# A change to a kernel

A Trainium2 kernel in raw Bass. Each change is traced through the code before it is run; then its result is given, and at the end why.

## The inputs

From the reference program:

~~~python
kernel_name = 'mk_seq_postln_d1_jaxref_r8_f0b7d1'
~~~

The reference program's inputs, by name, type and shape:

~~~text
L0_attn_w: float32 [16, 256, 128]
L0_attn_Wq: float32 [128, 128]
L0_attn_Wk: float32 [128, 128]
L0_attn_Wv: float32 [128, 128]
L0_attn_Wr: float32 [128, 128]
L0_attn_u_bias: float32 [16, 8]
L0_attn_v_bias: float32 [16, 8]
L0_ffn_Wg: float32 [128, 8]
L0_ffn_bg: float32 [8]
L0_ffn_W1: float32 [8, 128, 512]
L0_ffn_b1: float32 [8, 512]
L0_ffn_W2: float32 [8, 512, 128]
L0_ffn_b2: float32 [8, 128]
~~~

## The kernel

This version passes the check below. Parts that the changes do not touch are left out, as marked.

~~~python
from contextlib import ExitStack
import numpy as np
import concourse.bass as bass
from concourse import mybir
F32 = mybir.dt.float32
F32R = mybir.dt.float32r
ALU = mybir.AluOpType
ACT = mybir.ActivationFunctionType
AX = mybir.AxisListType
P = 128
B, L, D = 16, 256, 128
H = 16
DH = D // H
E, F = 8, 512
FC = F // P
TOK = B * L
SCALE = 1.0 / float(np.sqrt(np.float32(DH)))
EPS = 1e-5
NHI = 8
HALF = 2
LO = 16
SHIFT = HALF * LO
NREL = L + SHIFT
REL_PAD = 2 * L
GB = 2
GS = 2 * GB
NG = B // GB
STEP_TILES = 4
UNIT_STEPS = LO // STEP_TILES
PAIR = 2
PAIRS = H // PAIR
PAIR_UNITS = PAIR * HALF
PAIR_STEPS = PAIR_UNITS * UNIT_STEPS
STEPS = PAIRS * PAIR_STEPS
VG = 4
VQ = B // VG
VE = DH + 1
VW = 32
PV_LAG = UNIT_STEPS + 1
OUT_LAG = PV_LAG + UNIT_STEPS
TAIL = PV_LAG + 1
EARLY = B - 2 * GB
TILES = TOK // P
CHUNK = 512
CHUNKS = TOK // CHUNK
CT = CHUNK // P
HN = E * FC
def attention_moe_kernel(nc, w_tok, wT, WqT, WkT, WvT, WrT, u_bias, v_bias, sin_low, sin_up, ident_in, order_in,
                         Wg, bg, W1, b1T, W2, b2, out):
    with ExitStack() as whole:
        def sem(name):
            return whole.enter_context(nc.semaphore(name))
        def alloc(stack, name, shape, dt=F32):
            return stack.enter_context(nc.sbuf_tensor(name, shape, dt))
        def psum(stack, name, shape):
            return stack.enter_context(nc.psum_tensor(name, shape, F32))
        q_rel_dram = nc.dram_tensor("q_rel_dram", [D, HALF, NHI, 2, B, 2, LO], F32).ap()
        q_key_dram = nc.dram_tensor("q_key_dram", [D, HALF, B, NHI, 2, LO], F32).ap()
        key_dram = nc.dram_tensor("key_dram", [D, B, 2 * L], F32).ap()
        rel_table = nc.dram_tensor("rel_dram", [D, 2, 2, REL_PAD], F32)
        rel_dram = rel_table.ap()
        rel_windows = bass.AP(rel_table, 0, [[DH * 4 * REL_PAD, H], [SHIFT, NHI], [REL_PAD, DH * 4], [1, NREL]])
        gate_dram = nc.dram_tensor("gate_dram", [E, TOK], F32).ap()
        attn = alloc(whole, "attn", [P, TILES, D])
        x_sb = alloc(whole, "x_sb", [P, TILES, D])
        ident = alloc(whole, "ident", [P, P])
        att = ExitStack()
        v_all = alloc(att, "v_all", [P, TILES, H, DH + 1])
        q_rel = alloc(att, "q_rel", [P, HALF, NHI, B, 2, LO], F32R)
        q_key = alloc(att, "q_key", [P, HALF, NHI, B, 2, LO], F32R)
        keys = alloc(att, "keys", [P, PAIR, 2, L], F32R)
        rel = alloc(att, "rel", [P, PAIR, 2, NREL], F32R)
        def load_content(eng, rows, half, batches, loaded):
            for b in batches:
                eng.dma_start(
                    q_key[b * DH:(b + 1) * DH, half, :, b].bitcast(F32).rearrange("p h t x -> p h (t x)"),
                    q_key_dram[rows, half, b].rearrange("d h t x -> d h (t x)")).then_inc(loaded, 16)
        bias_loaded = sem("bias_loaded")
        wq_loaded = sem("wq_loaded")
        wkv_loaded = sem("wkv_loaded")
        wr_loaded = sem("wr_loaded")
        ident_loaded = sem("ident_loaded")
        wt_loaded = [sem(f"wt_loaded{i}") for i in range(4)]
        biases_scaled = sem("biases_scaled")
        rel_done = sem("rel_done")
        rel_high = sem("rel_high")
        rel_low = sem("rel_low")
        q_done = sem("q_done")
        k_done = sem("k_done")
        v_done = sem("v_done")
        u_full = sem("u_full")
        q_full = sem("q_full")
        k_full = sem("k_full")
        v_copied = sem("v_copied")
        content_high = sem("content_high")
        content_low = sem("content_low")
        high_done = sem("high_done")
        low_done = sem("low_done")
        stored = [sem(f"stored{i}") for i in range(2)]
        q_stored = [sem(f"q_stored{i}") for i in range(2)]
        rel_stored = sem("rel_stored")
        head_loaded = [sem(f"head_loaded{i}") for i in range(PAIR)]
        q_loaded = [sem(f"q_loaded{i}") for i in range(HALF)]
        zeroed = sem("zeroed")
        first_content = sem("first_content")
        STORES = 2
        with ExitStack() as st:
            wT_sb = attn[:].rearrange("p t d -> p (t d)")
            wq_sb = alloc(st, "wq_sb", [P, D])
            wk_sb = alloc(st, "wk_sb", [P, D])
            wv_sb = alloc(st, "wv_sb", [P, D])
            wr_sb = alloc(st, "wr_sb", [P, D])
            sins = alloc(st, "sins", [P, 2, REL_PAD])
            bias = alloc(st, "bias", [P, 4])
            rel_stage = alloc(st, "rel_stage", [P, 2, 2, REL_PAD], F32R)
            full_v = alloc(st, "full_v", [P, 2, GB, L + SHIFT])
            full_u = alloc(st, "full_u", [P, 2, GB, L])
            full_k = alloc(st, "full_k", [P, 2, GB, L])
            stage_rel = alloc(st, "stage_rel", [P, 2, HALF, NHI, 2, GS, 2, LO], F32R)
            stage_q = alloc(st, "stage_q", [P, 2, HALF, GB, NHI, 2, LO], F32R)
            stage_k = alloc(st, "stage_k", [P, 2, GB, 2, L], F32R)
            rel_ps = psum(st, "rel_ps", [P, 2, REL_PAD])
            q_ps = psum(st, "q_ps", [P, 2, CHUNK])
            k_ps = psum(st, "k_ps", [P, 2, CHUNK])
            v_ps = psum(st, "v_ps", [P, 2, CT, D])
            block = st.enter_context(nc.Block())
            def rel_view(slot, up, half):
                start = half * LO + up
                return full_v[:, slot, :, start:start + L].rearrange("p b (h x) -> p h b x", x=SHIFT)[:, :, :, 0:LO]
            def stage_view(c, up, half, part):
                place = (c % 2) * GB
                return stage_rel[:, (c // 2) % 2, half, :, up, place:place + GB, part, :]
            def key_view(slot, half):
                return full_u[:, slot].rearrange("p b (h a l) -> p b h a l", h=NHI, a=HALF)[:, :, :, half, :]
            @block.sync
            def _(sp):
                def load_tokens(c):
                    part = slice(c * 1024, (c + 1) * 1024)
                    sp.dma_start(wT_sb[:, part], wT[:, part]).then_inc(wt_loaded[c], 16)
                sp.dma_start(wq_sb[:], WqT).then_inc(wq_loaded, 16)
                load_tokens(0)
                sp.dma_start(bias[:, 0:1], u_bias).then_inc(bias_loaded, 16)
                sp.dma_start(bias[:, 1:2], v_bias).then_inc(bias_loaded, 16)
                sp.dma_start(wk_sb[:], WkT).then_inc(wkv_loaded, 16)
                sp.dma_start(wv_sb[:], WvT).then_inc(wkv_loaded, 16)
                load_tokens(1)
                sp.dma_start(wr_sb[:], WrT).then_inc(wr_loaded, 16)
                sp.dma_start(sins[:, 0, :], sin_low).then_inc(wr_loaded, 16)
                sp.dma_start(sins[:, 1, :], sin_up).then_inc(wr_loaded, 16)
                load_tokens(2)
                load_tokens(3)
                sp.dma_start(ident[:], ident_in).then_inc(ident_loaded, 16)
                for c in range(NG):
                    slot = c % 2
                    sp.wait_ge(content_high, c + 1)
                    sp.wait_ge(content_low, c + 1)
                    sp.dma_start(
                        q_key_dram[:, :, c * GB:(c + 1) * GB].rearrange("p a b h t x -> p a (b h t x)"),
                        stage_q[:, slot].bitcast(F32).rearrange("p a b h t x -> p a (b h t x)")).then_inc(
                            stored[slot], 16)
                    sp.dma_start(
                        key_dram[:, c * GB:(c + 1) * GB, :].rearrange("p b x -> p (b x)"),
                        stage_k[:, slot].bitcast(F32).rearrange("p b l x -> p (b l x)")).then_inc(stored[slot], 16)
                    if c == 1:
                        sp.wait_ge(rel_low, 1)
                        sp.dma_start(rel_dram.rearrange("p a b x -> p (a b x)"),
                                     rel_stage[:].bitcast(F32).rearrange("p a b x -> p (a b x)")).then_inc(
                                         rel_stored, 16)
                    if c % 2 == 1:
                        sp.wait_ge(high_done, c + 1)
                        sp.wait_ge(low_done, c + 1)
                        first = (c - 1) * GB
                        sp.dma_start(
                            q_rel_dram[:, :, :, :, first:first + GS].rearrange("p a h u b t x -> p (a h u) (b t x)"),
                            stage_rel[:, (c // 2) % 2].bitcast(F32).rearrange(
                                "p a h u b t x -> p (a h u) (b t x)")).then_inc(q_stored[(c // 2) % 2], 16)
                sp.wait_ge(rel_stored, 16)
                sp.dma_start(rel[:, 0].bitcast(F32).rearrange("p a x -> p (a x)"),
                             rel_windows[0]).then_inc(head_loaded[0], 16)
                for slot in range(2):
                    sp.wait_ge(stored[slot], 16 * STORES * (NG // 2))
                    sp.wait_ge(q_stored[slot], 16 * (NG // 4))
                sp.wait_ge(ident_loaded, 16)
            @block.tensor
            def _(pe):
                pe.wait_ge(wq_loaded, 16)
                for c in range(NG):
                    slot = c % 2
                    if c % 2 == 0:
                        pe.wait_ge(wt_loaded[c // 2], 16)
                    cols = wT_sb[:, c * CHUNK:(c + 1) * CHUNK]
                    if c >= 2:
                        pe.wait_ge(q_full, c - 1)
                    nc.tensor.matmul(q_ps[:, slot, :], wq_sb[:], cols, start=True, stop=True).then_inc(q_done, 1)
                    if c == 0:
                        pe.wait_ge(wkv_loaded, 16 * 2)
                    if c >= 2:
                        pe.wait_ge(k_full, c - 1)
                    nc.tensor.matmul(k_ps[:, slot, :], wk_sb[:], cols, start=True, stop=True).then_inc(k_done, 1)
                    if c >= 2:
                        pe.wait_ge(v_copied, c - 1)
                    for t in range(CT):
                        last = nc.tensor.matmul(v_ps[:, slot, t, :], cols[:, t * P:(t + 1) * P], wv_sb[:],
                                                start=True, stop=True)
                    last.then_inc(v_done, 1)
                    if c == 1:
                        pe.wait_ge(wr_loaded, 16 * 3)
                        for up in range(2):
                            last = nc.tensor.matmul(rel_ps[:, up, :], wr_sb[:], sins[:, up, :], start=True, stop=True)
                        last.then_inc(rel_done, 1)
            @block.scalar
            def _(act):
                act.wait_ge(biases_scaled, 1)
                for c in range(NG):
                    slot = c % 2
                    if c >= 2:
                        act.wait_ge(low_done, c - 1)
                        act.wait_ge(stored[slot], 16 * STORES * (c // 2))
                    if c >= 4:
                        act.wait_ge(q_stored[(c // 2) % 2], 16 * (c // 4))
                    act.wait_ge(q_done, c + 1)
                    src = q_ps[:, slot, :].rearrange("p (b i) -> p b i", b=GB)
                    nc.scalar.activation(full_u[:, slot], src, ACT.Identity, bias=bias[:, 2:3],
                                         scale=SCALE).then_inc(u_full, 1)
                    nc.scalar.activation(full_v[:, slot, :, 0:L], src, ACT.Identity,
                                         bias=bias[:, 3:4], scale=SCALE).then_inc(q_full, 1)
                    act.wait_ge(k_done, c + 1)
                    nc.scalar.copy(full_k[:, slot], k_ps[:, slot, :].rearrange("p (b i) -> p b i", b=GB)).then_inc(
                        k_full, 1)
                    act.wait_ge(u_full, c + 1)
                    for half in range(HALF):
                        nc.scalar.copy(stage_q[:, slot, half, :, :, 0, :], key_view(slot, half))
                    act.wait_ge(k_full, c + 1)
                    nc.scalar.copy(stage_k[:, slot, :, 0, :], full_k[:, slot]).then_inc(content_high, 1)
                    act.wait_ge(q_full, c + 1)
                    for up in range(2):
                        for half in range(HALF):
                            last = nc.scalar.copy(stage_view(c, up, half, 0), rel_view(slot, up, half))
                    last.then_inc(high_done, 1)
                    if c == 1:
                        act.wait_ge(rel_done, 1)
                        nc.scalar.copy(rel_stage[:, :, 0, :], rel_ps[:]).then_inc(rel_high, 1)
            @block.vector
            def _(dve):
                nc.vector.memset(full_v[:, :, :, L:L + SHIFT], 0.0)
                nc.vector.memset(v_all[:, :, :, DH:DH + 1], 1.0)
                dve.wait_ge(bias_loaded, 16 * 2)
                nc.vector.tensor_scalar(bias[:, 2:4], bias[:, 0:2], SCALE, None, ALU.mult).then_inc(biases_scaled, 1)
                for c in range(NG):
                    slot = c % 2
                    dve.wait_ge(v_done, c + 1)
                    nc.vector.tensor_copy(v_all[:, CT * c:CT * (c + 1), :, 0:DH],
                                          v_ps[:, slot].rearrange("p t (h d) -> p t h d", h=H)).then_inc(v_copied, 1)
                    dve.wait_ge(content_high, c + 1)
                    for half in range(HALF):
                        low, high = [stage_q[:, slot, half, :, :, part, :] for part in (1, 0)]
                        nc.vector.tensor_tensor(low, key_view(slot, half), high.bitcast(F32), ALU.subtract)
                    nc.vector.tensor_tensor(stage_k[:, slot, :, 1, :], full_k[:, slot],
                                            stage_k[:, slot, :, 0, :].bitcast(F32),
                                            ALU.subtract).then_inc(content_low, 1)
                    dve.wait_ge(high_done, c + 1)
                    for up in range(2):
                        for half in range(HALF):
                            low, high = [stage_view(c, up, half, part) for part in (1, 0)]
                            last = nc.vector.tensor_tensor(low, rel_view(slot, up, half), high.bitcast(F32),
                                                           ALU.subtract)
                    last.then_inc(low_done, 1)
                    if c == 1:
                        dve.wait_ge(rel_high, 1)
                        nc.vector.tensor_tensor(rel_stage[:, :, 1, :], rel_ps[:],
                                                rel_stage[:, :, 0, :].bitcast(F32),
                                                ALU.subtract).then_inc(rel_low, 1)
            @block.gpsimd
            def _(pool):
                nc.gpsimd.memset(q_rel[:].bitcast(F32), 0.0)
                nc.gpsimd.memset(q_key[:].bitcast(F32), 0.0).then_inc(zeroed, 1)
                pool.wait_ge(zeroed, 1)
                pool.wait_ge(content_high, NG)
                load_content(pool, slice(0, DH), 0, range(EARLY), first_content)
        x_loaded = sem("x_loaded")
        scores_done = sem("scores_done")
# ... lines 282 to 289 left out
        v_padded = sem("v_padded")
        v_high = sem("v_high")
        v_ready = sem("v_ready")
        turned_high = sem("turned_high")
# ... lines 294 to 296 left out
        Q_LOADED = 16 * (NHI + B)
        HEAD_LOADED = 16 * 2
        with ExitStack() as st:
            probsT = alloc(st, "probsT", [P, 2, 2, 2, NHI, B, LO], F32R)
            probs = alloc(st, "probs", [P, 2, STEP_TILES, L])
            v_head = alloc(st, "v_head", [P, PAIR, TILES, VW], F32R)
            v_full = alloc(st, "v_full", [P, TILES, VE])
            o_sb = alloc(st, "o_sb", [VG * VW, P])
            neg_max = alloc(st, "neg_max", [P, 2, STEP_TILES])
            low_sums = alloc(st, "low_sums", [P, B, VE])
            sums = alloc(st, "sums", [P, B, VE])
            recip = alloc(st, "recip", [P, B])
            s_ps = psum(st, "s_ps", [P, 2, STEP_TILES, L])
# ... lines 310 to 314 left out
            def o_bank(at):
                return o_last if at > STEPS and (at - STEPS) % 2 == 1 else o_ps
            def each_step(eng, step):
                for k in range(PAIR_STEPS):
                    step(0, k, k)
                with eng.Fori(1, PAIRS) as pair:
                    for k in range(PAIR_STEPS):
                        step(pair, k, PAIR_STEPS + k)
                for k in range(TAIL):
                    step(PAIRS, k, STEPS + k)
            def turned_views(unit, v, c):
                lo = (v % UNIT_STEPS) * STEP_TILES + 2 * c
                return [probsT[:, unit % 2, part, :, :, :, lo:lo + 2].rearrange("p j h b t -> p t j (h b)")
                        for part in range(2)]
            @block.sync
            def _(sp):
                def load_pair(pair, first):
                    for k in range(PAIR_UNITS):
                        hd = k // HALF
                        half = k % HALF
                        rows = bass.ds(pair * (PAIR * DH) + hd * DH, DH)
                        if not (first and k < 2):
                            sp.wait_ge(scores_done, pair * PAIR_STEPS + (k - 1) * UNIT_STEPS)
                        if half == 0:
                            sp.dma_start(
                                keys[:, hd].bitcast(F32).rearrange("p a x -> p (a x)"),
                                key_dram[rows].rearrange("d b x -> b d x")).then_inc(head_loaded[hd], 16)
                            if not (first and k == 0):
                                sp.dma_start(
                                    rel[:, hd].bitcast(F32).rearrange("p a x -> p (a x)"),
                                    rel_windows[bass.ds(pair * PAIR + hd, 1)].rearrange(
                                        "o g r x -> (o g) r x")).then_inc(head_loaded[hd], 16)
                        for hi in range(NHI):
                            r = (NHI - 1 - hi) * 2 * DH
                            sp.dma_start(
                                q_rel[r:r + 2 * DH, half, hi].bitcast(F32).rearrange("p b t x -> p (b t x)"),
                                q_rel_dram[rows, half, hi].rearrange("d u b t x -> d u (b t x)")).then_inc(
                                    q_loaded[half], 16)
                        if not (first and k == 0):
                            load_content(sp, rows, half, range(B), q_loaded[half])
                load_pair(0, True)
                sp.dma_start(x_sb[:], w_tok.rearrange("t p d -> p t d")).then_inc(x_loaded, 16)
                with sp.Fori(1, PAIRS) as pair:
                    load_pair(pair, False)
            @block.gpsimd
            def _(pool):
                load_content(pool, slice(0, DH), 0, range(EARLY, B), first_content)
                nc.gpsimd.memset(v_head[:].bitcast(F32), 0.0).then_inc(v_padded, 1)
                pool.wait_ge(v_padded, 1)
                def values(pair, first):
                    for hd in range(PAIR):
                        if not first:
                            pool.wait_ge(pv_done, pair * PAIR_STEPS + (hd - 1) * HALF * UNIT_STEPS)
                        if not (first and hd == 0):
                            pool.wait_ge(v_ready, pair * PAIR + hd)
                        full = v_all[:, :, bass.ds(pair * PAIR + hd, 1), :].rearrange("p t h d -> p t (h d)")
                        nc.gpsimd.tensor_copy(v_head[:, hd, :, 0:VE], full)
                        nc.gpsimd.tensor_copy(v_full[:], full).then_inc(v_high, 1)
                        pool.wait_ge(v_high, pair * PAIR + (hd + 1))
                        nc.gpsimd.tensor_tensor(v_head[:, hd, :, VE:2 * VE], v_full[:],
                                                v_head[:, hd, :, 0:VE].bitcast(F32),
                                                ALU.subtract).then_inc(v_ready, 1)
                values(0, True)
                with pool.Fori(1, PAIRS) as pair:
                    values(pair, False)
            @block.tensor
            def _(pe):
                def scores(pair, k, at):
                    unit = k // UNIT_STEPS
                    half = unit % HALF
                    hd = unit // HALF
                    if k % UNIT_STEPS == 0:
                        other_queue = 16 * B if half == 0 else 0
                        pe.wait_ge(q_loaded[half],
                                   pair * (PAIR * Q_LOADED) + ((unit // HALF + 1) * Q_LOADED - other_queue))
                        if at == 0:
                            pe.wait_ge(first_content, 16 * B)
                        if half == 0:
                            pe.wait_ge(head_loaded[hd], pair * HEAD_LOADED + HEAD_LOADED)
                    if at >= 2:
                        pe.wait_ge(exp_done, pair * PAIR_STEPS + (k - 1))
                    for t in range(STEP_TILES):
                        lo = (k % UNIT_STEPS) * STEP_TILES + t
                        start = SHIFT - 1 - (half * LO + lo)
                        q_r = [q_rel[:, half, :, :, x, lo].rearrange("p h b -> p (h b)") for x in range(2)]
                        r = [rel[:, hd, x, start:start + L] for x in range(2)]
                        q_k = [q_key[:, half, :, :, x, lo].rearrange("p h b -> p (h b)") for x in range(2)]
                        ks = [keys[:, hd, x, :] for x in range(2)]
                        o = s_ps[:, k % 2, t, :]
                        nc.tensor.matmul(o, q_r[0], r[0], start=True, stop=False)
# ... lines 405 to 410 left out
                def turn_out(pair, k, at):
                    v = k - PV_LAG - 1
                    q = v % UNIT_STEPS
                    pe.wait_ge(o_copied, pair * PAIR_STEPS + (v + 1))
                    if q == 0 and at > PV_LAG + UNIT_STEPS:
                        pe.wait_ge(summed, pair * PAIR_UNITS + v // UNIT_STEPS)
                    nc.tensor.transpose(ot_ps[:, q * VG:(q + 1) * VG, :].rearrange("p g x -> p (g x)"), o_sb[:],
                                        ident[:]).then_inc(o_turned, 1)
                def values(pair, k, at):
                    v = k - PV_LAG
                    q = v % UNIT_STEPS
                    unit = v // UNIT_STEPS
                    hd = (unit // HALF) % PAIR
                    if q == 0:
                        pe.wait_ge(turned_low, pair * (2 * PAIR_STEPS) + 2 * (v + UNIT_STEPS))
                        pe.wait_ge(v_ready, pair * PAIR + (unit // HALF + 1))
                    if PV_LAG < at <= STEPS:
                        pe.wait_ge(o_copied, pair * PAIR_STEPS + v)
                    elif at > STEPS + 1:
                        pe.wait_ge(o_copied, pair * PAIR_STEPS + (v - 1))
                    for g in range(VG):
                        b = q * VG + g
                        for n in range(4):
                            part, jh = n // 2, n % 2
                            last = nc.tensor.matmul(o_bank(at)[:, g, :], v_head[:, hd, 2 * b + jh, :],
                                                    probsT[:, unit % 2, part, jh, :, b, :], start=n == 0, stop=n == 3)
                    last.then_inc(pv_done, 1)
# ... lines 438 to 461 left out
            def _(dve):
                def low_parts(pair, k, c):
                    v = k - 1
                    dve.wait_ge(turned_high, pair * (2 * PAIR_STEPS) + (2 * v + c + 1))
                    high, low = turned_views(v // UNIT_STEPS, v, c)
                    nc.vector.tensor_tensor(low, t_ps[:, c], high.bitcast(F32), ALU.subtract).then_inc(turned_low, 1)
                def step(pair, k, at):
                    if at < STEPS:
                        dve.wait_ge(scores_done, pair * PAIR_STEPS + (k + 1))
                        nc.vector.tensor_reduce(neg_max[:, k % 2, :], s_ps[:, k % 2], axis=AX.X, op=ALU.max,
                                                negate=True).then_inc(max_done, 1)
                    if 1 <= at <= STEPS:
                        for c in range(2):
                            low_parts(pair, k, c)
                    if PV_LAG <= at < STEPS + PV_LAG:
                        v = k - PV_LAG
                        dve.wait_ge(pv_done, pair * PAIR_STEPS + (v + 1))
                        if at > PV_LAG:
                            dve.wait_ge(o_turned, pair * PAIR_STEPS + v)
                        for g in range(VG):
                            last = nc.vector.tensor_copy(o_sb[g * VW:(g + 1) * VW, :], o_bank(at)[:, g, :])
                        last.then_inc(o_copied, 1)
                    out = at >= OUT_LAG and (k - OUT_LAG) % UNIT_STEPS == 0
                    n = (k - OUT_LAG) // UNIT_STEPS
                    if out:
                        dve.wait_ge(o_turned, pair * PAIR_STEPS + (n + 1) * UNIT_STEPS)
                        nc.vector.tensor_copy(low_sums[:], ot_ps[:, :, VE:2 * VE]).then_inc(low_moved, 1)
                        dve.wait_ge(low_moved, pair * PAIR_UNITS + (n + 1))
                        nc.vector.tensor_tensor(sums[:], ot_ps[:, :, 0:VE], low_sums[:], ALU.add).then_inc(summed, 1)
                        dve.wait_ge(summed, pair * PAIR_UNITS + (n + 1))
                        nc.vector.reciprocal(recip[:], sums[:, :, DH]).then_inc(recip_done, 1)
                        dve.wait_ge(recip_done, pair * PAIR_UNITS + (n + 1))
                        head_cols = bass.ds(pair * (PAIR * DH) + (n // HALF) * DH, DH)
                        dst = attn[:].rearrange("p (b a) d -> p b a d", a=HALF)[:, :, n % HALF, head_cols]
                        nc.vector.tensor_tensor(dst, sums[:, :, 0:DH], recip[:].unsqueeze(2).to_broadcast([P, B, DH]),
                                                ALU.mult).then_inc(o_scaled, 1)
                each_step(dve, step)
            @block.scalar
            def _(act):
                def step(pair, k, at):
                    if 1 <= at <= STEPS:
                        v = k - 1
                        unit = v // UNIT_STEPS
                        for c in range(2):
                            if v % UNIT_STEPS == 0 and c == 0 and at > 2 * UNIT_STEPS:
                                act.wait_ge(pv_done, pair * PAIR_STEPS + (unit - 1) * UNIT_STEPS)
                            act.wait_ge(turned, pair * (2 * PAIR_STEPS) + (2 * v + c + 1))
                            high, low = turned_views(unit, v, c)
                            nc.scalar.copy(high, t_ps[:, c]).then_inc(turned_high, 1)
                    if at < STEPS:
                        act.wait_ge(max_done, pair * PAIR_STEPS + (k + 1))
                        if at >= 2:
                            act.wait_ge(turned, pair * (2 * PAIR_STEPS) + 2 * (k - 1))
                        for t in range(STEP_TILES):
                            last = nc.scalar.activation(probs[:, k % 2, t, :], s_ps[:, k % 2, t, :], ACT.Exp,
                                                        bias=neg_max[:, k % 2, t:t + 1], scale=1.0)
                        last.then_inc(exp_done, 1)
                each_step(act, step)
# ... lines 520 to 542 left out
        MORE = 5
# ... lines 544 to 553 left out
        HE = E // 2
        gate_sb = attn[:].rearrange("p (u e a) d -> p u e (a d)", u=2, e=HE)
        def spread_gates(sp, c, half):
            cols = gate_dram[half * HE:(half + 1) * HE, c * CHUNK:(c + 1) * CHUNK]
            sp.dma_start(gate_sb[:, half], cols.partition_broadcast(P)).then_inc(gates_spread[half], 16)
        with ExitStack() as st:
            w1_sb = alloc(st, "w1_sb", [P, E, F])
# ... lines 561 to 584 left out
            def _(sp):
                sp.wait_ge(x_loaded, 16)
                sp.dma_start(wg_sb[:], Wg).then_inc(more_loaded, 16)
                sp.dma_start(bg_sb[:], bg.partition_broadcast(P)).then_inc(more_loaded, 16)
                sp.dma_start(order[:], order_in).then_inc(more_loaded, 16)
                sp.dma_start(b1_sb[:], b1T).then_inc(more_loaded, 16)
                sp.dma_start(b2_sb[:], b2).then_inc(more_loaded, 16)
                sp.dma_start(w1_sb[:], W1.rearrange("e d f -> d e f")).then_inc(w1_loaded, 16)
                sp.dma_start(w2_sb[:], W2.rearrange("e (c p) d -> p e c d", p=P)).then_inc(w2_loaded, 16)
                sp.wait_ge(g_copied[0], 1)
                sp.dma_start(gate_dram[:, 0:CHUNK], gT[:, 0:CHUNK]).then_inc(first_stored, 16)
                sp.wait_ge(first_stored, 16)
                for half in range(2):
                    spread_gates(sp, 0, half)
                for part in range(2):
                    sp.wait_ge(g_copied[part], CHUNKS // 2)
                sp.dma_start(gate_dram[:, CHUNK:TOK], gT[:, CHUNK:TOK]).then_inc(g_stored, 16)
            @block.gpsimd
            def _(pool):
                pool.wait_ge(x_loaded, 16)
                for c in range(CHUNKS):
                    tiles = slice(c * CT, (c + 1) * CT)
                    nc.gpsimd.tensor_tensor(attn[:, tiles, :], attn[:, tiles, :], x_sb[:, tiles, :],
                                            ALU.add).then_inc(residual_added, 1)
                for n, (low, raw, high) in enumerate(weights):
                    pool.wait_ge(w_high, n + 1)
                    nc.gpsimd.tensor_tensor(low, raw, high.bitcast(F32), ALU.subtract)
            @block.vector
            def _(dve):
                links = [0]
                def link(ins):
                    links[0] += 1
                    ins.then_inc(chain, 1)
                    dve.wait_ge(chain, links[0])
                def spread(row):
                    return row.unsqueeze(2).to_broadcast([P, TILES, E])
# ... lines 621 to 638 left out
                def low_part(c):
                    dve.wait_ge(x_high, c + 1)
                    dve.wait_ge(x_copied, c + 1)
                    cols = slice(c * CHUNK, (c + 1) * CHUNK)
                    nc.vector.tensor_tensor(xl[:, cols], xfull[:, c % 2].rearrange("p a b -> p (a b)"),
                                            xh[:, cols].bitcast(F32), ALU.subtract).then_inc(x_low, 1)
                for c in range(CHUNKS + 2):
                    if c < CHUNKS:
# ... lines 647 to 655 left out
                link(nc.vector.tensor_reduce(red[:], logit[:], axis=AX.X, op=ALU.max))
                nc.vector.tensor_tensor(logit[:], logit[:], spread(red[:]), ALU.subtract).then_inc(shifted, 1)
                dve.wait_ge(exp_gates, 1)
                link(nc.vector.tensor_reduce(red[:], gate[:], axis=AX.X, op=ALU.add))
# ... lines 660 to 672 left out
                link(nc.vector.tensor_tensor(keep[:], picked[:, 0], picked[:, 1], ALU.add))
                nc.vector.tensor_tensor(gate[:], gate[:], keep[:], ALU.mult).then_inc(gates_done, 1)
                for c in range(1, CHUNKS, 2):
                    dve.wait_ge(g_turned, c + 1)
                    nc.vector.tensor_copy(gT[:, c * CHUNK:(c + 1) * CHUNK], g_ps[:, 1, :]).then_inc(g_copied[1], 1)
            @block.scalar
            def _(act):
                def take_root(c):
                    act.wait_ge(var_ready, c + 1)
                    tiles = slice(c * CT, (c + 1) * CT)
                    nc.scalar.activation(root[:, tiles], var[:, tiles], ACT.Sqrt).then_inc(root_done, 1)
                def high_parts(first, last):
                    for n in range(first, last):
                        if n % E == 0:
                            act.wait_ge(w2_loaded if n else w1_loaded, 16)
                        low, raw, high = weights[n]
                        nc.scalar.copy(high, raw).then_inc(w_high, 1)
                for c in range(2):
                    take_root(c)
                for c in range(CHUNKS):
                    if c + 2 < CHUNKS:
                        take_root(c + 2)
                    act.wait_ge(x_turned, c + 1)
                    if c >= 2:
                        act.wait_ge(logits_done, c - 1)
                        act.wait_ge(x_low, c - 1)
                    nc.scalar.copy(xh[:, c * CHUNK:(c + 1) * CHUNK],
                                   xt_ps[:, c % 4].rearrange("p a b -> p (a b)")).then_inc(x_high, 1)
                    nc.scalar.copy(xfull[:, c % 2], xt_ps[:, c % 4]).then_inc(x_copied, 1)
                    if c >= 2:
                        high_parts(3 * (c - 2), min(3 * (c - 1), 2 * E))
                act.wait_ge(shifted, 1)
                nc.scalar.activation(gate[:], logit[:], ACT.Exp).then_inc(exp_gates, 1)
                for c in range(0, CHUNKS, 2):
                    act.wait_ge(g_turned, c + 1)
                    nc.scalar.copy(gT[:, c * CHUNK:(c + 1) * CHUNK], g_ps[:, 0, :]).then_inc(g_copied[0], 1)
            @block.tensor
            def _(pe):
                def logits(c):
                    pe.wait_ge(x_copied, c + 1)
                    for t in range(CT):
                        n = c * CT + t
                        last = nc.tensor.matmul(l_ps[:, n * E:(n + 1) * E], xfull[:, c % 2, t, :], wg_sb[:],
                                                start=True, stop=True)
                    last.then_inc(logits_done, 1)
                pe.wait_ge(more_loaded, 16 * MORE)
                for c in range(CHUNKS):
                    pe.wait_ge(normed, c + 1)
                    if c >= 4:
                        pe.wait_ge(x_high, c - 3)
                        pe.wait_ge(x_copied, c - 3)
                    for t in range(CT):
                        last = nc.tensor.transpose(xt_ps[:, c % 4, t, :], x_sb[:, CT * c + t, :], ident[:])
                    last.then_inc(x_turned, 1)
                    if c:
                        logits(c - 1)
                logits(CHUNKS - 1)
                pe.wait_ge(gates_done, 1)
                for c in range(CHUNKS):
                    if c >= 2:
                        pe.wait_ge(g_copied[c % 2], c // 2)
                    for t in range(CT):
                        last = nc.tensor.transpose(g_ps[:, c % 2, t * P:(t + 1) * P],
                                                   gate[:, CT * c + t, :], ident[:])
                    last.then_inc(g_turned, 1)
# ... lines 738 to 750 left out
        LAGH = 3
        COPY_AT = 4
        TURN_AT = 8
        NORM_AT = 10
        VAR_AT = 13
        ROOT_AT = 16
        SCALE_AT = (19, 22)
        LINKS = 3
        with ExitStack() as st:
# ... lines 760 to 776 left out
            def each_chunk(eng, chunk):
                for s in range(2):
                    chunk(0, s, s > 0, True)
                with eng.Fori(1, CHUNKS // 2) as pair:
                    for s in range(2):
                        chunk(pair, s, True, True)
                chunk(CHUNKS // 2, 0, True, False)
# ... lines 784 to 822 left out
            def _(act):
                def chunk(pair, s, before, now):
                    c = pair * 2 + s
                    for n in range(HN):
                        if now:
                            act.wait_ge(h_gated, c * HN + (n + 1))
                            if before or n >= 4:
                                act.wait_ge(h_used, c * HN + (n - 3))
                            nc.scalar.activation(h_high[:, n % 4, :], h_sb[:, n % 4, :], ACT.Relu)
                            if before or n >= 2:
                                act.wait_ge(h_low_done, c * HN + (n - 1))
                            nc.scalar.activation(h_full[:, n % 2, :], h_sb[:, n % 4, :], ACT.Relu).then_inc(
                                h_relu_done, 1)
                        if n == COPY_AT and before:
                            act.wait_ge(h_used, c * HN)
                            if not isinstance(c, int) or c > 1:
                                act.wait_ge(y_turned, c - 1)
                            nc.scalar.copy(y_sb[:], y_ps[:, 1 - s, :]).then_inc(y_copied, 1)
                        if n == ROOT_AT and before:
                            act.wait_ge(var4, c)
                            nc.scalar.activation(root_sb[:], var_sb[:], ACT.Sqrt).then_inc(root4, 1)
                each_chunk(act, chunk)
            @block.vector
            def _(dve):
# ... lines 847 to 876 left out
                def chunk(pair, s, before, now):
                    c = pair * 2 + s
                    for n in range(HN):
                        if now:
# ... lines 881 to 885 left out
                            nc.vector.scalar_tensor_tensor(h_sb[:, n % 4, :], h_ps[:, n % 4, :], b1_sb[:, n:n + 1],
                                                           gate_sb[:, n // (HE * FC), (n // FC) % HE, :], ALU.add,
                                                           ALU.mult).then_inc(h_gated, 1)
                        if n == NORM_AT and before:
                            residual(c)
# ... lines 891 to 896 left out
            @block.gpsimd
            def _(pool):
                def chunk(pair, s, before, now):
                    c = pair * 2 + s
                    if not now:
                        return
                    for n in range(HN):
                        pool.wait_ge(h_relu_done, c * HN + (n + 1))
                        if before or n >= 4:
                            pool.wait_ge(h_used, c * HN + (n - 3))
                        nc.gpsimd.tensor_tensor(h_low[:, n % 4, :], h_full[:, n % 2, :],
                                                h_high[:, n % 4, :].bitcast(F32), ALU.subtract).then_inc(h_low_done, 1)
                each_chunk(pool, chunk)
            @block.sync
            def _(sp):
                def next_gates(c, half):
                    sp.wait_ge(h_gated, (c - 1) * HN + (half + 1) * HE * FC)
                    spread_gates(sp, c, half)
                sp.wait_ge(g_stored, 16)
                for c in range(CHUNKS + 1):
                    if c < CHUNKS - 1:
                        next_gates(c + 1, 0)
                    if c:
                        if c > 1:
                            sp.wait_ge(out_stored[c % 2], 16 * (c // 2))
                        sp.wait_ge(out_ready, c)
                        sp.dma_start(out[(c - 1) * CT:c * CT].rearrange("t p d -> p t d"),
                                     out_sb[:, (c - 1) % 2]).then_inc(out_stored[(c - 1) % 2], 16)
                    if c < CHUNKS - 1:
                        next_gates(c + 1, 1)
                for s in range(2):
                    sp.wait_ge(out_stored[s], 16 * (CHUNKS // 2))
# ... lines 929 to 935 left out
    low = np.zeros((D, REL_PAD), np.float32)
# ... lines 937 to 940 left out
def kernel(L0_attn_w, L0_attn_Wq, L0_attn_Wk, L0_attn_Wv, L0_attn_Wr, L0_attn_u_bias, L0_attn_v_bias, L0_ffn_Wg,
# ... lines 942 to 945 left out
    low, up = sinusoids()
    arrays = {
# ... lines 948 to 958 left out
        "order_in": np.tile(np.arange(E, 2 * E, dtype=np.float32), (P, 1)),
# ... lines 960 to 968 left out
    args = [nc.dram_tensor(n, a.shape, F32, kind="ExternalInput").ap() for n, a in arrays.items()]
    out = nc.dram_tensor("out_dram", (TILES, P, D), F32, kind="ExternalOutput").ap()
# ... lines 971 to 975 left out
~~~

## The check

Each version is built for the chip and then run in the instruction-level simulator with its race detector on. The run must end, and the outputs must be finite and agree with the reference within bounds. A version can fail by a data race, a semaphore race, a deadlock, NaN or inf, wrong values, a read of memory that it has not written, or a refusal by the build. The simulator fills memory that was never written with NaN and refuses most reads of bytes that still belong to an earlier tile.

## Change 1, to the kernel above

~~~diff
--- before.py
+++ after.py
@@ -56,10 +56,10 @@
             return stack.enter_context(nc.psum_tensor(name, shape, F32))
         q_rel_dram = nc.dram_tensor("q_rel_dram", [D, HALF, NHI, 2, B, 2, LO], F32).ap()
         q_key_dram = nc.dram_tensor("q_key_dram", [D, HALF, B, NHI, 2, LO], F32).ap()
-        key_dram = nc.dram_tensor("key_dram", [D, B, 2 * L], F32).ap()
-        rel_table = nc.dram_tensor("rel_dram", [D, 2, 2, REL_PAD], F32)
+        key_dram = nc.dram_tensor("key_dram", [D, B, L], F32).ap()
+        rel_table = nc.dram_tensor("rel_dram", [D, 2, REL_PAD], F32)
         rel_dram = rel_table.ap()
-        rel_windows = bass.AP(rel_table, 0, [[DH * 4 * REL_PAD, H], [SHIFT, NHI], [REL_PAD, DH * 4], [1, NREL]])
+        rel_windows = bass.AP(rel_table, 0, [[DH * 2 * REL_PAD, H], [SHIFT, NHI], [REL_PAD, DH * 2], [1, NREL]])
         gate_dram = nc.dram_tensor("gate_dram", [E, TOK], F32).ap()
         attn = alloc(whole, "attn", [P, TILES, D])
         x_sb = alloc(whole, "x_sb", [P, TILES, D])
@@ -70,6 +70,7 @@
         q_key = alloc(att, "q_key", [P, HALF, NHI, B, 2, LO], F32R)
         keys = alloc(att, "keys", [P, PAIR, 2, L], F32R)
         rel = alloc(att, "rel", [P, PAIR, 2, NREL], F32R)
+        head_full = alloc(att, "head_full", [P, L + NREL])
         def load_content(eng, rows, half, batches, loaded):
             for b in batches:
                 eng.dma_start(
@@ -83,8 +84,7 @@
         wt_loaded = [sem(f"wt_loaded{i}") for i in range(4)]
         biases_scaled = sem("biases_scaled")
         rel_done = sem("rel_done")
-        rel_high = sem("rel_high")
-        rel_low = sem("rel_low")
+        rel_copied = sem("rel_copied")
         q_done = sem("q_done")
         k_done = sem("k_done")
         v_done = sem("v_done")
@@ -99,10 +99,13 @@
         stored = [sem(f"stored{i}") for i in range(2)]
         q_stored = [sem(f"q_stored{i}") for i in range(2)]
         rel_stored = sem("rel_stored")
-        head_loaded = [sem(f"head_loaded{i}") for i in range(PAIR)]
+        head_loaded = sem("head_loaded")
+        head_high = sem("head_high")
+        head_split = sem("head_split")
         q_loaded = [sem(f"q_loaded{i}") for i in range(HALF)]
         zeroed = sem("zeroed")
         first_content = sem("first_content")
+        first_rel_loaded = sem("first_rel_loaded")
         STORES = 2
         with ExitStack() as st:
             wT_sb = attn[:].rearrange("p t d -> p (t d)")
@@ -112,13 +115,12 @@
             wr_sb = alloc(st, "wr_sb", [P, D])
             sins = alloc(st, "sins", [P, 2, REL_PAD])
             bias = alloc(st, "bias", [P, 4])
-            rel_stage = alloc(st, "rel_stage", [P, 2, 2, REL_PAD], F32R)
+            rel_sb = alloc(st, "rel_sb", [P, 2, REL_PAD])
             full_v = alloc(st, "full_v", [P, 2, GB, L + SHIFT])
             full_u = alloc(st, "full_u", [P, 2, GB, L])
             full_k = alloc(st, "full_k", [P, 2, GB, L])
             stage_rel = alloc(st, "stage_rel", [P, 2, HALF, NHI, 2, GS, 2, LO], F32R)
             stage_q = alloc(st, "stage_q", [P, 2, HALF, GB, NHI, 2, LO], F32R)
-            stage_k = alloc(st, "stage_k", [P, 2, GB, 2, L], F32R)
             rel_ps = psum(st, "rel_ps", [P, 2, REL_PAD])
             q_ps = psum(st, "q_ps", [P, 2, CHUNK])
             k_ps = psum(st, "k_ps", [P, 2, CHUNK])
@@ -152,6 +154,7 @@
                 sp.dma_start(ident[:], ident_in).then_inc(ident_loaded, 16)
                 for c in range(NG):
                     slot = c % 2
+                    sp.wait_ge(k_full, c + 1)
                     sp.wait_ge(content_high, c + 1)
                     sp.wait_ge(content_low, c + 1)
                     sp.dma_start(
@@ -160,12 +163,10 @@
                             stored[slot], 16)
                     sp.dma_start(
                         key_dram[:, c * GB:(c + 1) * GB, :].rearrange("p b x -> p (b x)"),
-                        stage_k[:, slot].bitcast(F32).rearrange("p b l x -> p (b l x)")).then_inc(stored[slot], 16)
+                        full_k[:, slot].rearrange("p b x -> p (b x)")).then_inc(stored[slot], 16)
                     if c == 1:
-                        sp.wait_ge(rel_low, 1)
-                        sp.dma_start(rel_dram.rearrange("p a b x -> p (a b x)"),
-                                     rel_stage[:].bitcast(F32).rearrange("p a b x -> p (a b x)")).then_inc(
-                                         rel_stored, 16)
+                        sp.wait_ge(rel_copied, 1)
+                        sp.dma_start(rel_dram, rel_sb[:]).then_inc(rel_stored, 16)
                     if c % 2 == 1:
                         sp.wait_ge(high_done, c + 1)
                         sp.wait_ge(low_done, c + 1)
@@ -175,8 +176,7 @@
                             stage_rel[:, (c // 2) % 2].bitcast(F32).rearrange(
                                 "p a h u b t x -> p (a h u) (b t x)")).then_inc(q_stored[(c // 2) % 2], 16)
                 sp.wait_ge(rel_stored, 16)
-                sp.dma_start(rel[:, 0].bitcast(F32).rearrange("p a x -> p (a x)"),
-                             rel_windows[0]).then_inc(head_loaded[0], 16)
+                sp.dma_start(head_full[:, L:L + NREL], rel_windows[0]).then_inc(first_rel_loaded, 16)
                 for slot in range(2):
                     sp.wait_ge(stored[slot], 16 * STORES * (NG // 2))
                     sp.wait_ge(q_stored[slot], 16 * (NG // 4))
@@ -229,9 +229,8 @@
                         k_full, 1)
                     act.wait_ge(u_full, c + 1)
                     for half in range(HALF):
-                        nc.scalar.copy(stage_q[:, slot, half, :, :, 0, :], key_view(slot, half))
-                    act.wait_ge(k_full, c + 1)
-                    nc.scalar.copy(stage_k[:, slot, :, 0, :], full_k[:, slot]).then_inc(content_high, 1)
+                        last = nc.scalar.copy(stage_q[:, slot, half, :, :, 0, :], key_view(slot, half))
+                    last.then_inc(content_high, 1)
                     act.wait_ge(q_full, c + 1)
                     for up in range(2):
                         for half in range(HALF):
@@ -239,7 +238,7 @@
                     last.then_inc(high_done, 1)
                     if c == 1:
                         act.wait_ge(rel_done, 1)
-                        nc.scalar.copy(rel_stage[:, :, 0, :], rel_ps[:]).then_inc(rel_high, 1)
+                        nc.scalar.copy(rel_sb[:], rel_ps[:]).then_inc(rel_copied, 1)
             @block.vector
             def _(dve):
                 nc.vector.memset(full_v[:, :, :, L:L + SHIFT], 0.0)
@@ -254,10 +253,8 @@
                     dve.wait_ge(content_high, c + 1)
                     for half in range(HALF):
                         low, high = [stage_q[:, slot, half, :, :, part, :] for part in (1, 0)]
-                        nc.vector.tensor_tensor(low, key_view(slot, half), high.bitcast(F32), ALU.subtract)
-                    nc.vector.tensor_tensor(stage_k[:, slot, :, 1, :], full_k[:, slot],
-                                            stage_k[:, slot, :, 0, :].bitcast(F32),
-                                            ALU.subtract).then_inc(content_low, 1)
+                        last = nc.vector.tensor_tensor(low, key_view(slot, half), high.bitcast(F32), ALU.subtract)
+                    last.then_inc(content_low, 1)
                     dve.wait_ge(high_done, c + 1)
                     for up in range(2):
                         for half in range(HALF):
@@ -265,11 +262,6 @@
                             last = nc.vector.tensor_tensor(low, rel_view(slot, up, half), high.bitcast(F32),
                                                            ALU.subtract)
                     last.then_inc(low_done, 1)
-                    if c == 1:
-                        dve.wait_ge(rel_high, 1)
-                        nc.vector.tensor_tensor(rel_stage[:, :, 1, :], rel_ps[:],
-                                                rel_stage[:, :, 0, :].bitcast(F32),
-                                                ALU.subtract).then_inc(rel_low, 1)
             @block.gpsimd
             def _(pool):
                 nc.gpsimd.memset(q_rel[:].bitcast(F32), 0.0)
@@ -336,14 +328,13 @@
                         if not (first and k < 2):
                             sp.wait_ge(scores_done, pair * PAIR_STEPS + (k - 1) * UNIT_STEPS)
                         if half == 0:
-                            sp.dma_start(
-                                keys[:, hd].bitcast(F32).rearrange("p a x -> p (a x)"),
-                                key_dram[rows].rearrange("d b x -> b d x")).then_inc(head_loaded[hd], 16)
                             if not (first and k == 0):
-                                sp.dma_start(
-                                    rel[:, hd].bitcast(F32).rearrange("p a x -> p (a x)"),
-                                    rel_windows[bass.ds(pair * PAIR + hd, 1)].rearrange(
-                                        "o g r x -> (o g) r x")).then_inc(head_loaded[hd], 16)
+                                sp.wait_ge(head_split, pair * PAIR + hd)
+                                sp.dma_start(head_full[:, L:L + NREL],
+                                             rel_windows[bass.ds(pair * PAIR + hd, 1)].rearrange(
+                                                 "o g r x -> (o g) r x")).then_inc(head_loaded, 16)
+                            sp.dma_start(head_full[:, 0:L],
+                                         key_dram[rows].rearrange("d b x -> b d x")).then_inc(head_loaded, 16)
                         for hi in range(NHI):
                             r = (NHI - 1 - hi) * 2 * DH
                             sp.dma_start(
@@ -361,8 +352,20 @@
                 load_content(pool, slice(0, DH), 0, range(EARLY, B), first_content)
                 nc.gpsimd.memset(v_head[:].bitcast(F32), 0.0).then_inc(v_padded, 1)
                 pool.wait_ge(v_padded, 1)
+                def split_head(pair, hd, first):
+                    pool.wait_ge(head_loaded, pair * (PAIR * HEAD_LOADED) + ((hd + 1) * HEAD_LOADED - 16))
+                    if first and hd == 0:
+                        pool.wait_ge(first_rel_loaded, 16)
+                    nc.gpsimd.tensor_copy(keys[:, hd, 0, :], head_full[:, 0:L])
+                    nc.gpsimd.tensor_copy(rel[:, hd, 0, :], head_full[:, L:L + NREL]).then_inc(head_high, 1)
+                    pool.wait_ge(head_high, pair * PAIR + (hd + 1))
+                    nc.gpsimd.tensor_tensor(keys[:, hd, 1, :], head_full[:, 0:L], keys[:, hd, 0, :].bitcast(F32),
+                                            ALU.subtract)
+                    nc.gpsimd.tensor_tensor(rel[:, hd, 1, :], head_full[:, L:L + NREL],
+                                            rel[:, hd, 0, :].bitcast(F32), ALU.subtract).then_inc(head_split, 1)
                 def values(pair, first):
                     for hd in range(PAIR):
+                        split_head(pair, hd, first)
                         if not first:
                             pool.wait_ge(pv_done, pair * PAIR_STEPS + (hd - 1) * HALF * UNIT_STEPS)
                         if not (first and hd == 0):
@@ -390,7 +393,7 @@
                         if at == 0:
                             pe.wait_ge(first_content, 16 * B)
                         if half == 0:
-                            pe.wait_ge(head_loaded[hd], pair * HEAD_LOADED + HEAD_LOADED)
+                            pe.wait_ge(head_split, pair * PAIR + (hd + 1))
                     if at >= 2:
                         pe.wait_ge(exp_done, pair * PAIR_STEPS + (k - 1))
                     for t in range(STEP_TILES):
~~~

### Trace

1. Hunks in order.
   - key_dram becomes [D, B, L], rel_dram [D, 2, REL_PAD], and the rel_windows strides follow.
   - head_full [P, L + NREL] is added to the `att` stack.
   - rel_high and rel_low become rel_copied. The head_loaded list becomes one semaphore. head_high, head_split and first_rel_loaded are new.
   - rel_stage becomes rel_sb, and stage_k goes.
   - First-block sync gains a k_full wait and stores full_k and rel_sb. The first window goes to head_full.
   - Scalar and vector drop the key and rel splits. content_high and content_low move to the last stage_q operation.
   - Second-block sync loads head_full. Pool gains split_head. Tensor waits for head_split.

2. DRAM geometry. A window has [SHIFT, NHI], [REL_PAD, 16], [1, 288], which is 8*16*288 = 36864 elements, and head_full[:, L:L+NREL] is 128*288 = 36864. The largest index is 15*8192 + 7*32 + 15*512 + 287 = 131071, the last of 128*2*512 = 131072. The partition is hi*16 + d*2 + up, while q_rel is filled at r with `d u`. Both sides take the rows of one window in the same (d, up) order; the reversed r pairs hi with its window shift exactly as the old window table did, since the [SHIFT, NHI] term is unchanged. Keys are [16, 8, 256] into 128 rows of 256, partition b*8 + d, which agrees with `q_key[b * DH:(b + 1) * DH`. Indices close.

3. Does the store of full_k read finished bytes, and is it kept from overwrite? `sp.wait_ge(k_full, c + 1)` precedes it. Scalar rewrites slot 0 at c = 2 after `act.wait_ge(stored[slot], 16 * STORES * (c // 2))`, which is 32, both stores of c = 0. At c = 6 it is 96, three trips of two. The next trip's stores cannot be issued before scalar has run past that wait, so no foreign increment meets it. Closed.

4. content_high used to sit on the stage_k copy. Now it sits on the second stage_q copy. Scalar is a strict FIFO by the Trainium skill's PSUM page, and the increment on the second copy stands for the first as well. Vector subtracts after `dve.wait_ge(content_high, c + 1)`. The Pool early load of batches 0 to 11 needs the stores of c = 0 to 5. content_high = 8 follows scalar's waits stored[0] >= 96 and stored[1] >= 96, which cover those stores. Closed.

5. rel_sb: scalar copies rel_ps after rel_done and raises rel_copied. Sync waits `rel_copied, 1`, stores, waits rel_stored 16, then loads the first window. rel_ps has no other reader now, and full_u is still guarded by low_done. Closed.

6. Count head_loaded. Pair 0, hd 0: only keys, total 16; Pool waits 0 + 32 - 16 = 16, plus first_rel_loaded 16 for the window. Pair 0, hd 1: two DMAs, total 48; the wait is 64 - 16 = 48. Pair 1: totals 80 and 112; waits 64 + 16 and 64 + 48. Pair 7 ends at 448 + 48 = 496, wait 496. Every wait needs all the increments issued by then. Later DMAs need head_split from a split that follows that wait, so no mixture meets it. Closed as a semaphore race.

7. Can head_full be overwritten while it is being read? Sync does `sp.wait_ge(head_split, pair * PAIR + hd)` before both loads of the next head: 1 for pair 0 hd 1, 2 for pair 1 hd 0, 15 for pair 7 hd 1. The keys load comes after the same wait. head_split is on the last of four Pool operations, and each core takes them in order over its own 16 partitions. The first keys DMA has no wait, but it touches only columns 0 to 255, while the window DMA touches 256 to 543. Closed.

8. Can Pool overwrite keys[:, hd] while PE reads the previous pair? The load for pair 1 hd 0 is issued after scores_done >= 16 - 4 = 12, and hd 0 of pair 0 ends at 8. For hd 1 it is after 20, and pair 0 ends at 16. Pool's head_loaded wait carries that order on. Last pair, hd 1: 112 + 4 = 116, past 112. The scores_done increment is left out, though the same thresholds already guard q_rel. PE reads after `pe.wait_ge(head_split, pair * PAIR + (hd + 1))`. Closed.

9. Read after write inside split_head: the two high copies run, head_high is on the second, and Pool waits pair*2 + hd + 1 before subtracting. The Trainium skill's GPSIMD page warns that consecutive Pool instructions are no barrier between cores; here each subtraction reads the same partitions that its own core wrote, and a wait is present as well. All operands are SBUF, legal for GPSIMD, and the F32R outputs round on write, so high + low restores the operand.

10. Deadlock? Pool order is split(0,0), values(0,0), split(0,1), values(0,1), split(1,0), values(1,0), and so on.
   - split(0,1) needs sync at k = 2: scores_done 4 and head_split 1, both reachable.
   - split(1,0) needs scores_done 12 and head_split 2; PE step 16 needs head_split 3.
   - values(1,0) waits pv_done 8, reached by step 12. split(1,1) needs scores_done 20, and PE needs head_split 4 at step 24.
   - values(1,1) waits pv_done 16, reached at step 20. PE needs its v_ready at step 29.
   - split(2,0) needs scores_done 28 and head_split 4; PE needs head_split 5 at step 32.
   Each need precedes its use, and later pairs repeat with 16 added. Closed.

11. Does head_full fit? Bytes per partition in the second block:
   - attn 16384, x_sb 16384, ident 512, v_all 18432, q_rel 32768, q_key 32768, keys 4096, rel 4608, head_full 2176: 128128.
   - probsT 65536, probs 8192, v_head 8192, v_full 1152, o_sb 512, neg_max 32, low_sums 576, sums 576, recip 64: 84832.
   - Sum 212960. The Trainium skill's SBUF page gives about 208 KiB usable, 212992 at that figure: 32 bytes remain.
   Every size is a multiple of 32, so padding to 32 adds nothing. The printed rows fit, but any small reservation, or an SBUF tensor among the lines left out, would exceed that figure. The first block is at 128128 + 64016 = 192144 and has room.

12. Weighing. No race, cycle or wrong index was found. The riskiest new access is the reuse of the single head_full, closed by `sp.wait_ge(head_split, pair * PAIR + hd)`. The remaining doubt is space: 32 bytes below an approximate limit, which would show as a refusal by the build. The forecast is a pass, with that refusal as the main alternative.

Verdict before the run: it passes the check (chance of passing: 69 in 100).

### Result

The version was refused by the build.

~~~text
AssertionError: ran out of SBUF while allocating tensor sums (dt.float32[128, 16, 9]); need 576B, have 512B (base=228832, top=229344)
  line 974, in kernel: attention_moe_kernel(nc, *args, out)
  line 299, in attention_moe_kernel: sums = alloc(st, "sums", [P, B, VE])
  line 54, in alloc: return stack.enter_context(nc.sbuf_tensor(name, shape, dt))
~~~

## Trying a fix

The build has 512 B left between base 228832 and top 229344 when `sums` asks for 576 B; `recip` still needs 64 B. Step 11's rows before `sums` add up to 212320 B, so base holds 16512 B more, 128 beyond a 16 KiB scratch, and top is 32 below 224 KiB. The block therefore ends at 229472, 128 B too high. The 2176 B of `head_full` in `att` set this off, since `rel_stage` and `stage_k` were freed only in the first block. A repair must free 128 B in the second block. `low_sums` can go: its values can be copied into `sums`, and the add can run there in place. That frees 576 B and keeps `head_full`, which the change needs.

~~~diff
--- before.py
+++ after.py
@@ -296,5 +296,4 @@
             o_sb = alloc(st, "o_sb", [VG * VW, P])
             neg_max = alloc(st, "neg_max", [P, 2, STEP_TILES])
-            low_sums = alloc(st, "low_sums", [P, B, VE])
             sums = alloc(st, "sums", [P, B, VE])
             recip = alloc(st, "recip", [P, B])
@@ -489,7 +488,7 @@
                     if out:
                         dve.wait_ge(o_turned, pair * PAIR_STEPS + (n + 1) * UNIT_STEPS)
-                        nc.vector.tensor_copy(low_sums[:], ot_ps[:, :, VE:2 * VE]).then_inc(low_moved, 1)
+                        nc.vector.tensor_copy(sums[:], ot_ps[:, :, VE:2 * VE]).then_inc(low_moved, 1)
                         dve.wait_ge(low_moved, pair * PAIR_UNITS + (n + 1))
-                        nc.vector.tensor_tensor(sums[:], ot_ps[:, :, 0:VE], low_sums[:], ALU.add).then_inc(summed, 1)
+                        nc.vector.tensor_tensor(sums[:], ot_ps[:, :, 0:VE], sums[:], ALU.add).then_inc(summed, 1)
                         dve.wait_ge(summed, pair * PAIR_UNITS + (n + 1))
                         nc.vector.reciprocal(recip[:], sums[:, :, DH]).then_inc(recip_done, 1)
~~~

The block now ends at 228896, 448 B below top. The add reads and writes the same elements after the `low_moved` wait. The new risk is the copy overwriting `sums` while the previous multiply reads it. The `o_turned` wait before the copy depends on `o_copied` increments that vector issues after that multiply, also in the tail, so the order holds. A fault hidden behind the refusal remains possible, but the trace's counts for `head_loaded` and `head_split` hold on recount. Chance of passing: 88 in 100.

The patched version passed the check.

The pass confirms that the block fits and that the in-place add keeps values and order; the patched version was not run on a chip. The patch cures the fault and keeps all of the change. It frees 576 B where 128 would do, and gives up only the separate buffer for the low sums. That the block ends at 229472 or 228896 assumes no further SBUF tensor among the lines left out, which the pass does not prove.

## Why change 1 failed

Every SBUF tensor that is open at once must fit between the allocator's base and top, padding and reservations included. The exact limits come from the build's message; the SBUF page that step 11 cites describes the 16 KiB of scratch and gives only about 208 KiB usable. Before the change the printed tensors of the second block needed 210784 of the 212832 bytes on offer, so 2048 were to spare.

On a chip. The build refuses this version, so no program exists and nothing reaches a chip.

The trace in hindsight. Step 11 reached the right place and failed at its limit. Its sum of 212960 is correct, but "about 208 KiB usable, 212992 at that figure: 32 bytes remain" set the block against an approximate figure. The real room was 212832, which is 160 bytes less: 128 at the base and 32 at the top. Step 11 itself said that any small reservation would exceed the figure, yet step 12 forecast a pass.

The printed code showed the danger: 2176 bytes added to a kernel at 210784, with a remainder of 32 bytes against a limit the page marks with ≈. The exact 160 bytes needed knowledge of the allocator.

Step 9 said that "F32R outputs round on write" for these Pool copies without naming a source. The refusal left that and the ordering of steps 3 to 10 untested. The patched version leaves those lines as they were and passes, so the check found no race, deadlock or wrong value in them. No second fault showed.

To carry over. When a change adds or enlarges an SBUF tensor, add up in bytes every block in which it is open, and treat a remainder of tens of bytes under the approximate 208 KiB as no margin, since here the allocator offered 160 bytes less.
